# A change to a kernel

A Trainium2 kernel in raw Bass. Each change is traced through the code before it is run; then its result is given, and at the end why.

## The inputs

The reference program's inputs, by name, type and shape:

~~~text
x: float32 [8, 256, 128]
ctx_1024: float32 [8, 64, 128]
mask_SxS2_if1: int32 [256, 64]
mask_BxS2_bk0: bool [8, 64]
L0_xattn_w_sim: float32 [384]
L0_xattn_b_sim: float32 [1]
L0_xattn_W_qv: float32 [512, 128]
L0_xattn_b_qv: float32 [128]
L0_ffn_gate_w: float32 [128, 8]
L0_ffn_gate_b: float32 [8]
L0_ffn_w1: float32 [8, 128, 512]
L0_ffn_b1: float32 [8, 512]
L0_ffn_w2: float32 [8, 512, 128]
L0_ffn_b2: float32 [8, 128]
L1_xattn_Wq: float32 [128, 128]
L1_xattn_bq: float32 [128]
L1_xattn_Wk: float32 [128, 128]
L1_xattn_bk: float32 [128]
L1_xattn_Wv: float32 [128, 128]
L1_xattn_bv: float32 [128]
L1_xattn_Wo: float32 [128, 128]
L1_xattn_bo: float32 [128]
L1_ffn_bn_gamma: float32 [128]
L1_ffn_bn_beta: float32 [128]
L1_ffn_w_q: float32 [2048, 128]
L1_ffn_keys_p: float32 [8, 32, 2, 128]
L1_ffn_down: float32 [8192, 128]
L1_ffn_up: float32 [8192, 128]
L2_xattn_q_w: float32 [128, 128]
L2_xattn_q_b: float32 [128]
L2_xattn_kv_w: float32 [128, 256]
L2_xattn_kv_b: float32 [256]
L2_xattn_proj_w: float32 [128, 128]
L2_xattn_proj_b: float32 [128]
L2_ffn_router_w0: float32 [128, 32]
L2_ffn_wg0: float32 [32, 128, 64]
L2_ffn_wu0: float32 [32, 128, 64]
L2_ffn_wd0: float32 [32, 64, 128]
L2_ffn_router_w1: float32 [128, 32]
L2_ffn_wg1: float32 [32, 128, 64]
L2_ffn_wu1: float32 [32, 128, 64]
L2_ffn_wd1: float32 [32, 64, 128]
L3_xattn_Wq: float32 [128, 1024]
L3_xattn_bq: float32 [1024]
L3_xattn_Wk: float32 [128, 1024]
L3_xattn_bk: float32 [1024]
L3_xattn_Wv: float32 [128, 1024]
L3_xattn_bv: float32 [1024]
L3_xattn_Wo: float32 [1024, 128]
L3_xattn_bo: float32 [128]
L3_xattn_ln_gamma: float32 [128]
L3_xattn_ln_beta: float32 [128]
L3_ffn_gate_w: float32 [64, 128]
L3_ffn_gate_bias: float32 [64]
L3_ffn_We_gate: float32 [64, 128, 64]
L3_ffn_We_up: float32 [64, 128, 64]
L3_ffn_We_down: float32 [64, 64, 128]
L3_ffn_Ws_gate: float32 [128, 64]
L3_ffn_Ws_up: float32 [128, 64]
L3_ffn_Ws_down: float32 [64, 128]
~~~

## The kernel

This version passes the check below. Parts that the changes do not touch are left out, as marked.

~~~python
from contextlib import ExitStack
import concourse.bass as bass
from concourse import mybir
F32 = mybir.dt.float32
F32R = mybir.dt.float32r
BF16 = mybir.dt.bfloat16
I32 = mybir.dt.int32
U32 = mybir.dt.uint32
U8 = mybir.dt.uint8
ALU = mybir.AluOpType
ACT = mybir.ActivationFunctionType
AX = mybir.AxisListType
P = 128
D = 128
B, S, C = 8, 256, 64
T = B * S
NT = T // P
BLK = 512
NB = T // BLK
TPB = BLK // P
H = 16
HC = H * C
# ... lines 23 to 40 left out
    def settle(self, ins):
        self.mark(ins)
        self.wait()
# ... lines 44 to 58 left out
COLS = {}
ROWS = {}
def _place(table, names):
    at = 0
# ... lines 63 to 70 left out
class Core:
# ... lines 72 to 79 left out
        self.XN = sb("XN", [P, NT, D])
        self.XT = sb("XT", [P, T])
        self.RA = sb("RA", [P, 12288])
        self.RB = sb("RB", [P, 16384])
        self.RC = sb("RC", [P, 8448])
        self.RW = sb("RW", [P, 4096])
        self.identf = sb("identf", [P, P])
# ... lines 87 to 92 left out
        self.before = sb("before", [P, G3 * G3])
        self.gates = sb("gates", [P, 2 * E2 + E3])
        self.eps = sb("eps", [P, 1])
        self.cols = sb("cols", [P, NCOLS])
        self.rows = sb("rows", [P, NROWS])
        self.ctxT = sb("ctxT", [P, B * C])
# ... lines 99 to 101 left out
        self.PS = ctx.enter_context(nc.psum_tensor("PS", [P, 8, BLK], F32))
        self.PB = self.PS[:].bitcast(BF16)
    def rounded(self, name, region, at, width, partitions=P):
# ... lines 105 to 114 left out
    def col(self, name, k=0):
        at, _ = COLS[name]
        return self.cols[:, at + k:at + k + 1]
    def row(self, name):
        at, width = ROWS[name]
        return self.rows[:, at:at + width]
def over(ap, axis, n):
    ap = ap.unsqueeze(axis)
    shape = list(ap.shape)
    shape[axis] = n
    return ap.broadcast_to(shape)
# ... lines 126 to 133 left out
        self.xt_ready = k.sem(f"{name}_xt_ready")
# ... lines 135 to 139 left out
def norm_vector(dve, k, nm, own, loaded=None, between=None):
    st, mom = k.stats, k.mom
    mean2, dif, m2, difsq, var, mean, std, rstd = (mom[:, j, :] for j in range(8))
    if not nm.counted:
        for t in range(NT):
            if loaded and t % TPB == 0:
                dve.wait_ge(loaded[t // TPB], 16)
            own.mark(dve.bn_stats(st[:, t, :], nm.src[:, t, :]))
        own.wait()
    own.mark(dve.tensor_tensor(mean2, st[:, :, 1], st[:, :, 4], ALU.add))
    own.mark(dve.tensor_tensor(dif, st[:, :, 1], st[:, :, 4], ALU.subtract))
    own.settle(dve.tensor_tensor(m2, st[:, :, 2], st[:, :, 5], ALU.add))
    own.mark(dve.tensor_scalar(mean, mean2, 0.5, None, ALU.mult))
    own.settle(dve.scalar_tensor_tensor(difsq, dif, D / 4.0, dif, ALU.mult, ALU.mult))
    dve.tensor_tensor(var, difsq, m2, ALU.add).then_inc(nm.var_ready, 1)
    if between:
        between()
    dve.wait_ge(nm.std_ready, 1)
    own.settle(dve.reciprocal(rstd, std))
    for t in range(NT):
        dve.tensor_scalar(k.XN[:, t, :], nm.src[:, t, :], mean[:, t:t + 1], rstd[:, t:t + 1],
                          ALU.subtract, ALU.mult).then_inc(nm.xn_ready, 1)
def norm_scalar(act, k, nm, first=None, high=None):
    act.wait_ge(nm.var_ready, 1)
    act.activation(k.mom[:, 6, :], k.mom[:, 4, :], ACT.Sqrt, bias=k.eps[:, 0:1],
                   scale=1.0 / D).then_inc(nm.std_ready, 1)
# ... lines 166 to 174 left out
    def __init__(self, k, name, src, region, at, counted=False):
# ... lines 176 to 186 left out
def norm_tensor(pe, k, nm, behind=None):
    for t in range(NT):
        pe.wait_ge(nm.xn_ready, t + 1)
        mm = pe.transpose(k.PS[:, t // TPB, bass.ts(t % TPB, P)], k.XN[:, t, :], k.identf[:])
# ... lines 191 to 196 left out
def setup(k):
# ... lines 198 to 204 left out
    k.l2f_loaded, k.l3x_loaded = k.lasting_sem("l2f_loaded"), k.lasting_sem("l3x_loaded")
# ... lines 206 to 219 left out
    with nc.Block() as block:
        @block.sync
        def _(sp):
# ... lines 223 to 226 left out
        def _(pool):
# ... lines 228 to 265 left out
    own.settle(pool.affine_select(out=k.identb[:], in_=k.identb[:], compare_op=ALU.not_equal, fill=1.0, base=0,
                                  pattern=[[-1, P]], channel_multiplier=1))
    pool.wait_ge(k.zeroed, 3)
    own.settle(pool.affine_select(out=k.head16[:], in_=k.head16[:], compare_op=ALU.is_ge, fill=0.0, base=0,
                                  pattern=[[-(P // H), H]], channel_multiplier=1))
    own.settle(pool.affine_select(out=k.head16[:], in_=k.head16[:], compare_op=ALU.is_ge, fill=0.0,
                                  base=P // H - 1, pattern=[[P // H, H]], channel_multiplier=-1))
# ... lines 273 to 277 left out
    own.settle(pool.affine_select(out=k.before[:], in_=k.before[:], compare_op=ALU.is_gt, fill=0.0, base=0,
                                  pattern=[[1, G3], [-1, G3]], channel_multiplier=0))
class Pieces:
    def __init__(self, k, name, region, at, pieces, rows=P):
# ... lines 282 to 292 left out
    def pair(self, at, width=P):
        return self.cut(at, width)[1:]
class Split:
# ... lines 296 to 298 left out
    def round(self, act, span):
        whole, high, rest = span
        act.activation(rest, whole, ACT.Copy).then_inc(self.rounded, 1)
    def subtract(self, pool, n, span):
        whole, high, rest = span
# ... lines 304 to 306 left out
    def finish(self, act, n, span):
        whole, high, rest = span
# ... lines 309 to 312 left out
    for _ in range(times):
        pe.matmul(k.PS[:, bank, 0:P], k.identf[:], k.identf[:], start=True, stop=True)
def similarity_attention(k):
    nc, PS, RB = k.nc, k.PS, k.RB
    nm = Norm(k, "l0x", k.X)
# ... lines 318 to 326 left out
    max_ready, shifted, exped = k.sem("l0x_max_ready"), k.sem("l0x_shifted"), k.sem("l0x_exped")
# ... lines 328 to 350 left out
    SIM, MT, BC, HC = 4, 6, 6, 7
    sim_ps = PS[:, SIM:SIM + 2, :].rearrange("p a (t c) -> p (a t) c", c=C)
    q2 = qmax.rearrange("p (b j) -> p j b", j=2)
    with nc.Block() as block:
        @block.sync
        def _(sp):
            loads(sp, k)
        @block.gpsimd
        def _(pool):
# ... lines 360 to 372 left out
        def _(dve):
# ... lines 374 to 424 left out
        def _(act):
# ... lines 426 to 436 left out
            for q in range(NB):
                act.wait_ge(at_turned, q + 1)
                act.activation(AT[:, bass.ts(q, BLK)], PS[0:C, q, :], ACT.Copy).then_inc(at_ready, 1)
            for q in range(NB):
                act.wait_ge(hq_done, q + 1)
                act.wait_ge(f3_ready, q + 1)
                act.activation(HQ[:, bass.ts(q, BLK)], PS[:, q, :], ACT.Copy).then_inc(hq_ready, 1)
# ... lines 444 to 450 left out
        def _(pe):
# ... lines 452 to 454 left out
            for t in range(NT):
                b = t // 2
                if t % TPB == 0:
                    pe.wait_ge(nm.xt_ready, t // TPB + 1)
# ... lines 459 to 506 left out
    def __init__(self, gate, up, down, bias=0.0, spread=None, fresh=True):
        self.gate, self.up, self.down, self.bias = gate, up, down, bias
        self.spread, self.fresh = spread, fresh
        self.rows = gate[0].shape[1]
# ... lines 511 to 524 left out
        self.first, self.jobs, self.needs = first, jobs, needs
# ... lines 526 to 528 left out
class Experts:
    GATE, UP, ACC, TURN = 0, 2, 6, 7
    def __init__(self, k, name, passes, func, nm, ring, later=None):
        self.k, self.passes, self.func = k, passes, func
        self.nm, self.XH, self.XL, self.later = nm, nm.XH, nm.XL, later
        region, at = ring
# ... lines 535 to 546 left out
        self.out_added = k.sem(f"{name}_out_added")
# ... lines 548 to 556 left out
        rest = k.rounded(f"{name}_hid_rest", "RB", 5 * BLK, 5 * BLK)
# ... lines 558 to 596 left out
def experts_tensor(pe, e, r, extra=None):
    k, K, PS = e.k, e.K, e.k.PS
    def down(j, c, st):
        pe.wait_ge(e.hidden_ready, j * K + c + 1)
        rows = slice(0, st.rows)
# ... lines 602 to 607 left out
    def block(j, i, g, steps, before):
# ... lines 609 to 614 left out
        for c, st in enumerate(steps):
# ... lines 616 to 620 left out
            product3(pe, PS[0:st.rows, e.GATE + c % e.gates, :], st.gate, x, True, True).then_inc(e.gate_ready, 1)
            if st.up is not None:
# ... lines 623 to 625 left out
                product3(pe, PS[0:st.rows, e.UP + c % 2, :], st.up, x, True, True).then_inc(e.up_ready, 1)
# ... lines 627 to 649 left out
def experts_scalar(act, e, r):
    PS, K = e.k.PS, e.K
    def copy_sum(blocks):
        act.wait_ge(e.down_done, blocks * K)
        act.activation(e.OT, PS[:, e.ACC, :], ACT.Copy).then_inc(e.acc_read, 1)
    def round_hidden(j, c, st):
        act.wait_ge(e.weighted, j * K + c + 1)
        wait_user(act, e.down_done, e.slot_user(j, c))
        act.activation(e.HIGH[c][0:st.rows, :], e.HID[c][0:st.rows, :], ACT.Copy).then_inc(e.rounded, 1)
    def block(j, i, g, steps, before):
        for c, st in enumerate(steps):
# ... lines 661 to 664 left out
            act.activation(gate, gate, e.func, bias=st.bias).then_inc(e.acted, 1)
# ... lines 666 to 680 left out
def experts_vector(dve, e, count=True):
    k, PS, K = e.k, e.k.PS, e.K
    place = lambda slots, c, st: slots[c][0:st.rows, :]
    def add_sum(block, i):
        dve.wait_ge(e.out_turned, block)
        x = k.X[:, bass.ts(i, TPB), :].rearrange("p t d -> p (t d)")
        dve.tensor_tensor(x, x, PS[:, e.TURN, :], ALU.add).then_inc(e.out_added, 1)
# ... lines 688 to 691 left out
    def block(j, i, g, steps, before):
        for c, st in enumerate(steps):
            m = j * K + c
            rows = slice(0, st.rows)
# ... lines 696 to 699 left out
            if st.up is not None:
# ... lines 701 to 705 left out
                else:
                    dve.tensor_tensor(product, factor, up, ALU.mult).then_inc(e.multiplied, 1)
# ... lines 708 to 711 left out
            dve.tensor_tensor(place(e.HID, c, st), factor, PS[rows, e.GATE + c % e.gates, :],
                              ALU.mult).then_inc(e.weighted, 1)
# ... lines 714 to 721 left out
def experts_sync(sp, e, r, between=None):
    k = e.k
    for q in range(NB):
        sp.wait_ge(r.wt_ready, q + 1)
        sp.dma_start(r.kept[:, bass.ts(q, BLK)], r.WT[:, bass.ts(q, BLK)]).then_inc(r.kept_ready[q], 16)
    for at, (g, i, c, n) in enumerate(e.spread_steps()):
# ... lines 728 to 733 left out
        rows = over(r.kept[first:first + count, bass.ts(i, BLK)], 0, P // count)
        sp.dma_start(e.ring[n % SLOTS], rows).then_inc(e.spread_loaded[n % SLOTS], 16)
        if between and n == 9:
            between(g * NB + i)
def experts_gpsimd(pool, e):
    def block(j, i, g, steps, before):
        for c, st in enumerate(steps):
            pool.wait_ge(e.rounded, j * e.K + c + 1)
            wait_user(pool, e.down_done, e.slot_user(j, c))
            hid, high, rest = (slots[c][0:st.rows, :] for slots in (e.HID, e.HIGH, e.REST))
            pool.tensor_tensor(rest, hid, high, ALU.subtract).then_inc(e.hidden_ready, 1)
# ... lines 745 to 748 left out
class Route:
    LOGITS, TURN = 4, 4
    def __init__(self, k, name, experts, groups):
        self.k, self.E, self.G, self.R = k, experts, groups, NT * groups
        n = NT * groups * experts
        RB = k.RB
        self.rows = lambda at: RB[:, at:at + n].rearrange("p (r e) -> p r e", e=experts)
        self.L, self.W, self.T1, self.T2 = (self.rows(at) for at in (0, 1024, 2048, 3072))
        self.top = RB[:, 5632:5632 + 8 * self.R].rearrange("p (r j) -> p r j", j=8)
        self.at = RB[:, 5888:5888 + 8 * self.R].bitcast(U32).rearrange("p (r j) -> p r j", j=8)
# ... lines 759 to 761 left out
        self.kept = k.nc.dram_tensor(f"{name}_kept", (groups * experts, T), F32, kind="Internal").ap()
        self.kept_ready = [k.sem(f"{name}_kept_ready{q}") for q in range(NB)]
        self.logits_ready = k.sem(f"{name}_logits_ready")
        self.shifted = k.sem(f"{name}_route_shifted")
# ... lines 766 to 770 left out
def route_logits(pe, k, r, nm, gate, b):
    w = r.G * r.E
    pe.wait_ge(nm.xt_ready, b + 1)
    for t in range(TPB * b, TPB * (b + 1)):
        mm = pe.matmul(r.logits[:, bass.ts(t, w)], k.XT[:, bass.ts(t, P)], gate, start=True, stop=True)
    if b == NB - 1:
        mm.then_inc(r.logits_ready, 1)
def route_top2(dve, k, r, own, bias, renormalise):
# ... lines 779 to 787 left out
    dve.tensor_tensor(r.W, r.L, r.top[:, :, 0:1].broadcast_to([P, r.R, r.E]), ALU.subtract).then_inc(r.shifted, 1)
# ... lines 789 to 804 left out
    dve.tensor_tensor(r.W, r.W, over(r.rz, 2, r.E), ALU.mult).then_inc(r.w_ready, 1)
def route_exp(act, r):
    act.wait_ge(r.shifted, 1)
# ... lines 808 to 812 left out
        mm = pe.transpose(k.PS[0:r.G * r.E, r.TURN + t // TPB, bass.ts(t % TPB, P)], w, k.identf[:])
        if t % TPB == TPB - 1:
            mm.then_inc(r.w_turned, 1)
def route_store(act, k, r):
    for q in range(NB):
        act.wait_ge(r.w_turned, q + 1)
        act.activation(r.WT[:, bass.ts(q, BLK)], k.PS[0:r.G * r.E, r.TURN + q, :], ACT.Copy).then_inc(r.wt_ready, 1)
def gelu_experts(k):
    nm, r = SplitNorm(k, "l0f", k.X, "RB", 8320, counted=True), Route(k, "l0f", E0, 1)
# ... lines 822 to 829 left out
    with k.nc.Block() as block:
        @block.sync
        def _(sp):
            experts_sync(sp, ex, r)
        @block.gpsimd
        def _(pool):
# ... lines 836 to 838 left out
        def _(dve):
# ... lines 840 to 844 left out
        def _(act):
# ... lines 846 to 850 left out
        def _(pe):
# ... lines 852 to 854 left out
def narrow_attention(k, n, wa, mask, per_tile, before=None, ahead=None):
    nc, PS, RB = k.nc, k.PS, k.RB
    nm = Norm(k, f"l{n}x", k.X, counted=(n == 1))
    s = lambda what: k.sem(f"l{n}x_{what}")
    vec, gps, bv_loaded = s("vector"), s("gpsimd"), s("bv_loaded")
    v_ready, v_biased, v_placed, k_ready, k_placed = s("v_ready"), s("v_biased"), s("v_placed"), s("k_ready"), s("k_placed")
    bk_masked, q_ready, q_stored, biased = s("bk_masked"), s("q_ready"), s("q_stored"), s("biased")
    score_ready, shifted, exped, p_turned, p_stored = s("score_ready"), s("shifted"), s("exped"), s("p_turned"), s("p_stored")
    pv_ready, scaled, out_ready, out_added = s("pv_ready"), s("scaled"), s("out_ready"), s("out_added")
    wq, wk, wv, wo = (wa[:, m, :] for m in range(4))
# ... lines 865 to 867 left out
    QT = RB[:, 6144:8192]
    SS = [RB[:, 8192 + HC * r:8192 + HC * (r + 1)] for r in range(4)]
    PT = [RB[:, 12288 + HC * r:12288 + HC * (r + 1)] for r in range(2)]
# ... lines 871 to 876 left out
    TURN, PV, OUT, KB = 4, 6, 7, 7
    score = [PS[:, 2 * r:2 * r + 2, :].rearrange("p a f -> p (a f)") for r in range(2)]
    turn_ps = PS[:, TURN:TURN + 2, :].rearrange("p a f -> p (a f)")
    v_ps = turn_ps.rearrange("p (b t e) -> p b t e", b=B, t=4)
    heads = lambda a: a.rearrange("p (h c) -> p h c", c=C)
    scale = (D // H) ** -0.5
    with nc.Block() as block:
        @block.sync
        def _(sp):
            sp.dma_start(bv, k.dram[f"bv{n}"].broadcast_to([P, D])).then_inc(bv_loaded, 16)
# ... lines 887 to 889 left out
        def _(dve):
            own = Tally(dve, vec)
            dve.tensor_scalar(masked_bk, k.head8[:], k.col(f"bk{n}"), None, ALU.mult).then_inc(bk_masked, 1)
            norm_vector(dve, k, nm, own)
            dve.wait_ge(bv_loaded, 16)
            dve.wait_ge(v_ready, B)
            for h in range(2):
                half = slice(h * B // 2, (h + 1) * B // 2)
                dve.tensor_tensor(Vb[:, half].rearrange("p b t e -> p b (t e)"),
                                  v_ps[:, half].rearrange("p b t e -> p b (t e)"), over(bv, 1, B // 2),
                                  ALU.add).then_inc(v_biased, 1)
            dve.wait_ge(nm.xn_ready, NT)
            dve.tensor_tensor(k.X[:], k.X[:], over(k.row(f"bo{n}"), 1, NT), ALU.add).then_inc(biased, 1)
            def normalise(t):
# ... lines 904 to 907 left out
                dve.tensor_tensor(oT[t % 2], rec[t % 2], PS[:, PV, 0:P], ALU.mult).then_inc(scaled, 1)
            def add_out(t):
# ... lines 910 to 912 left out
                dve.tensor_tensor(k.X[:, t, :], k.X[:, t, :], PS[:, OUT, 0:D], ALU.add).then_inc(out_added, 1)
            for t in range(NT):
                dve.wait_ge(score_ready, t + 1)
# ... lines 916 to 918 left out
                dve.tensor_tensor(heads(SS[t % 4]), heads(score[t % 2]), over(top[t % 2], 2, C),
                                  ALU.subtract).then_inc(shifted, 1)
# ... lines 921 to 934 left out
        def _(act):
            act.wait_ge(bk_masked, 1)
            act.wait_ge(k_ready, 1)
            for h in range(H // 2):
                act.activation(Kh[:, :, h, :], PS[:, KB, :].rearrange("p (b c) -> p b c", b=B), ACT.Identity,
                               bias=masked_bk[:, h:h + 1], scale=k.head8[:, h:h + 1]).then_inc(k_placed, 1)
            act.wait_ge(nm.var_ready, 1)
            act.activation(k.mom[:, 6, :], k.mom[:, 4, :], ACT.Sqrt, bias=k.eps[:, 0:1],
                           scale=1.0 / D).then_inc(nm.std_ready, 1)
            act.preload_act_table(ACT.Exp)
            def store_x(q):
                act.wait_ge(nm.xt_turned, q + 1)
                act.activation(k.XT[:, bass.ts(q, BLK)], PS[:, q, :], ACT.Copy).then_inc(nm.xt_ready, 1)
            def store_q(q):
                act.wait_ge(q_ready, q + 1)
                act.activation(QT[:, bass.ts(q, BLK)], PS[:, PV + q % 2, :], ACT.Identity,
                               bias=k.col(f"bq{n}")).then_inc(q_stored, 1)
# ... lines 952 to 956 left out
            def exp(t):
                act.wait_ge(shifted, t + 1)
                act.activation(SS[t % 4], SS[t % 4], ACT.Exp, scale=scale).then_inc(exped, 1)
# ... lines 960 to 965 left out
            for t in range(NT):
# ... lines 967 to 969 left out
                act.activation(PT[t % 2], turn_ps, ACT.Copy).then_inc(p_stored, 1)
# ... lines 971 to 977 left out
        def _(pool):
            k.clear_last(pool)
            pool.wait_ge(nm.xn_ready, NT)
            for h in range(2):
                half = slice(h * B // 2, (h + 1) * B // 2)
                pool.wait_ge(v_biased, h + 1)
                for u in range(2):
                    m = over(over(k.vmask[:, u, :], 1, 4), 1, B // 2)
                    pool.tensor_tensor(V[:, half, :, u, :], Vb[:, half], m, ALU.mult).then_inc(v_placed, 1)
# ... lines 987 to 990 left out
        def _(pe):
            pe.wait_ge(k.att_loaded, 64)
            pe.wait_ge(k.masks_made, 2)
            pe.matmul(PS[:, KB, :], wk, k.ctxT[:], start=True, stop=True).then_inc(k_ready, 1)
            for b in range(B):
# ... lines 996 to 998 left out
                mm.then_inc(v_ready, 1)
            def make_q(q):
                pe.wait_ge(nm.xt_ready, q + 1)
                if q == 1:
                    pe.wait_ge(k_placed, H // 2)
                if q >= 2:
                    pe.wait_ge(q_stored, q - 1)
                pe.matmul(PS[:, PV + q % 2, :], wq, k.XT[:, bass.ts(q, BLK)], start=True,
                          stop=True).then_inc(q_ready, 1)
            norm_tensor(pe, k, nm, behind=make_q)
            def scores(t):
                b = t // 2
                pe.wait_ge(q_stored, t // TPB + 1)
                if t >= 2:
                    pe.wait_ge(shifted, t - 1)
                for h in range(2):
                    rows = slice(64 * h, 64 * h + 64)
                    pe.matmul(score[t % 2][:, bass.ts(h, BLK)], QT[rows, bass.ts(t, P)], Kf[rows, b, :], start=True,
                              stop=False)
                for h in range(2):
                    m = mask[:, t % 2, :] if per_tile else mask[:, b, :]
                    mm = pe.matmul(heads(score[t % 2][:, bass.ts(h, BLK)]), k.identb[:], over(m, 1, H // 2),
                                   start=False, stop=True)
                mm.then_inc(score_ready, 1)
            def turn(t):
                pe.wait_ge(exped, t + 1)
                if t >= 1:
                    pe.wait_ge(p_stored, t)
# ... lines 1027 to 1029 left out
            def values(t):
                pe.wait_ge(p_stored, t + 1)
# ... lines 1032 to 1043 left out
            def output(t):
                pe.wait_ge(scaled, t + 1)
                if t >= 1:
                    pe.wait_ge(out_added, t)
                pe.matmul(PS[:, OUT, 0:D], oT[t % 2], wo, start=True, stop=True).then_inc(out_ready, 1)
            for q in range(NB):
                pe.wait_ge(nm.xt_ready, q + 1)
# ... lines 1051 to 1054 left out
            pe.wait_ge(q_stored, NB)
# ... lines 1056 to 1068 left out
def product_keys(k):
    nc, PS, RA, RB, RC = k.nc, k.PS, k.RA, k.RB, k.RC
    nm = Norm(k, "l1f", k.X, counted=True)
# ... lines 1072 to 1078 left out
    m_ready, out_ready, out_added = s("m_ready"), s("out_ready"), s("out_added")
# ... lines 1080 to 1093 left out
    mv, bstd, brstd, scale, shift, tmp = (k.mom[:, j, 0:2] for j in range(6))
    OUT, SP, Z, WF = 6, 7, 6, 7
# ... lines 1096 to 1100 left out
    with nc.Block() as block:
        @block.vector
        def _(dve):
            own = Tally(dve, vec)
            norm_vector(dve, k, nm, own)
            for q in range(NB):
                dve.wait_ge(nm.xt_ready, q + 1)
# ... lines 1108 to 1114 left out
            dve.tensor_tensor(shift[:, 0:1], k.col("beta"), tmp[:, 0:1], ALU.subtract).then_inc(bn_ready, 1)
# ... lines 1116 to 1127 left out
            def weigh(n, r, q):
# ... lines 1129 to 1132 left out
                dve.tensor_tensor(M[r].rearrange("p (c t) -> p c t", c=8), gt.rearrange("p (c t) -> p c t", c=8),
                                  zT[:, :, bass.ts(n, P)], ALU.mult).then_inc(m_ready, 1)
            def add_out(n):
                dve.wait_ge(out_ready, n + 1)
                dve.tensor_tensor(k.X[:, n, :], k.X[:, n, :], PS[:, OUT, 0:D], ALU.add).then_inc(out_added, 1)
            def step(n, t, q):
# ... lines 1139 to 1144 left out
                for h in range(NH):
                    dve.wait_ge(sig_ready, n * NH + h + 1)
                    dve.scalar_tensor_tensor(A[h], A[h], v8[:, h, 7:8], SG[h % 2], ALU.is_ge,
                                             ALU.mult).then_inc(g_ready, 1)
# ... lines 1149 to 1160 left out
        def _(act):
            act.wait_ge(wf_ready, 1)
            act.activation(Wf, PS[:, WF, :], ACT.Copy).then_inc(wf_stored, 1)
            norm_scalar(act, k, nm)
            act.wait_ge(bn_var, 1)
            act.activation(bstd[:, 0:1], mv[:, 1:2], ACT.Sqrt, bias=k.eps[:, 0:1]).then_inc(bn_std, 1)
            act.wait_ge(bn_ready, 1)
            def gelu(m, c, q):
                act.wait_ge(z_ready, m + 1)
                act.activation(zT[:, c, bass.ts(q, BLK)], PS[:, Z + c % 2, :], ACT.Gelu).then_inc(z_stored, 1)
            def batch_normed(n, r):
                if known(n, 2):
                    act.wait_ge(s_ready, n - 1)
                act.activation(xb[r], k.XT[:, bass.ts(n, P)], ACT.Identity, bias=shift[:, 0:1],
                               scale=scale[:, 0:1]).then_inc(xb_ready, 1)
            def store_s(n, r):
# ... lines 1177 to 1179 left out
                act.activation(Ssb[r], PS[:, SP, :], ACT.Copy).then_inc(s_stored, 1)
# ... lines 1181 to 1205 left out
        def _(pool):
            k.clear_last(pool)
            def step(n, t, q):
                r = t % 2
                pool.wait_ge(s_stored, n + 1)
                for h in range(NH):
                    if known(n, 1):
                        pool.wait_ge(g_turned, (n - 1) * NH + h + 1)
                    pool.tensor_tensor(*pair_scores(r, h), ALU.add).then_inc(added, 1)
            run_tiles(pool, step)
        @block.tensor
        def _(pe):
# ... lines 1218 to 1223 left out
            pe.wait_ge(nm.xt_ready, NB)
# ... lines 1225 to 1241 left out
            def output(n, r):
                pe.wait_ge(m_ready, n + 1)
                if known(n, 1):
                    pe.wait_ge(out_added, n)
# ... lines 1246 to 1249 left out
            def step(n, t, q):
# ... lines 1251 to 1254 left out
                if not last:
                    if known(n, 2):
                        pe.wait_ge(out_added, n - 1)
# ... lines 1258 to 1275 left out
def attention_2(k):
    def load(sp):
        sp.wait_ge(k.l0f_loaded, 48)
        for g in range(2):
            for n, m in enumerate("gud"):
                sp.dma_start(k.RA[:, 6144 * g + 2048 * n:6144 * g + 2048 * (n + 1)],
                             k.dram[f"w{m}2_{g}"]).then_inc(k.l2f_loaded, 16)
# ... lines 1283 to 1287 left out
def silu_experts(k):
    nm, r = SplitNorm(k, "l2f", k.X, "RB", 8320, counted=True), Route(k, "l2f", E2, 2)
# ... lines 1290 to 1294 left out
    def jobs(j, i, g, c):
# ... lines 1296 to 1301 left out
    for g, w in enumerate((k.l2f_first, second)):
        passes.append([Step(*(w.pair(m * n + c * P) for m in range(3)), spread=(E2 * g + 2 * c, 2))
# ... lines 1304 to 1306 left out
    with k.nc.Block() as block:
        @block.sync
        def _(sp):
            def load(j):
                if j == NB:
                    sp.wait_ge(ex.acc_read, NB)
                    for n, m in enumerate("qkvo"):
                        sp.dma_start(k.RA[:, bass.ts(n, 1024)], k.dram[f"w{m}3"]).then_inc(k.l3x_loaded, 16)
            sp.wait_ge(k.l2f_loaded, 96)
            experts_sync(sp, ex, r, between=load)
        @block.gpsimd
        def _(pool):
# ... lines 1319 to 1321 left out
        def _(dve):
# ... lines 1323 to 1327 left out
        def _(act):
# ... lines 1329 to 1333 left out
        def _(pe):
            norm_tensor(pe, k, nm, behind=lambda b: route_logits(pe, k, r, nm, k.gates[:, 0:2 * E2], b))
            experts_tensor(pe, ex, r)
class PostNorm:
    def __init__(self, k):
        self.k, self.nm, self.shifted = k, Norm(k, "l3y", k.XN, turn=False, counted=True), k.sem("l3y_shifted")
    def vector(self, dve, own, out_added):
        k = self.k
        dve.wait_ge(out_added, NT)
        norm_vector(dve, k, self.nm, own)
        dve.wait_ge(self.nm.xn_ready, NT)
        own.settle(dve.tensor_tensor(k.XN[:], k.XN[:], over(k.row("ln_gamma"), 1, NT), ALU.mult))
        dve.wait_ge(self.shifted, 1)
        dve.tensor_tensor(k.X[:], k.X[:], k.XN[:], ALU.add)
    def scalar(self, act):
        norm_scalar(act, self.k, self.nm)
    def gpsimd(self, pool):
        k = self.k
        pool.tensor_tensor(k.X[:], k.X[:], over(k.row("ln_beta"), 1, NT), ALU.add).then_inc(self.shifted, 1)
def attention_3(k):
    nc, PS, RA, RB, RW = k.nc, k.PS, k.RA, k.RB, k.RW
# ... lines 1355 to 1379 stand in the diff
        @block.sync
        def _(sp):
            sp.wait_ge(k.keys_loaded, 64)
            sp.wait_ge(k.att_loaded, 64)
            sp.dma_start(k.RC[:, 0:4096], k.dram["wg3"]).then_inc(k.l3f_loaded, 16)
            sp.dma_start(k.RC[:, 4096:8192], k.dram["wu3"]).then_inc(k.l3f_loaded, 16)
            sp.dma_start(k.RC[:, 8192:8256], k.dram["wgs3"]).then_inc(k.l3f_loaded, 16)
            sp.dma_start(k.RC[:, 8256:8320], k.dram["wus3"]).then_inc(k.l3f_loaded, 16)
            sp.dma_start(k.RC[0:FH, 8320:8448], k.dram["wds3"]).then_inc(k.l3f_loaded, 16)
            sp.wait_ge(out_added, NT)
            sp.dma_start(k.RB[:, 12288:16384], k.dram["wd3"]).then_inc(k.l3d_loaded, 16)
# ... lines 1391 to 1397 stand in the diff
            def add_out(t):
# ... lines 1399 to 1405 stand in the diff
                dve.reciprocal(rec[t % 4], tot[t % 4]).then_inc(summed, 1)
            for t in range(NT):
                dve.wait_ge(score_ready, t + 1)
                if t >= 4:
                    dve.wait_ge(p_turned, t - 3)
# ... lines 1411 to 1420 stand in the diff
                    add_out(t - 3)
                if t >= 4:
                    own.mark(count_tile(dve, k, k.XN, t - 4, out_added, t - 3, None))
            total(NT - 1)
            for t in range(NT - 3, NT):
                add_out(t)
                own.mark(count_tile(dve, k, k.XN, t - 1, out_added, t, None))
            own.settle(count_tile(dve, k, k.XN, NT - 1, out_added, NT, None))
            post.vector(dve, own, out_added)
        @block.scalar
        def _(act):
            act.wait_ge(nm.var_ready, 1)
# ... lines 1433 to 1474 stand in the diff
                act.activation(PT, turn_ps, ACT.Copy).then_inc(p_stored, 1)
                if t + 2 < NT:
                    exp(t + 2)
                    ahead.round(act, ahead.span((t + 2) // 4, (t + 2) % 4))
                ahead.finish(act, t, ahead.span(t // 4, t % 4))
            post.scalar(act)
        @block.gpsimd
        def _(pool):
            k.clear_last(pool)
            for t in range(NT):
                pool.wait_ge(summed, t + 1)
                pool.tensor_tensor(heads(SS[t % 4]), heads(SS[t % 4]), over(rec[t % 4], 2, C),
                                   ALU.mult).then_inc(normed, 1)
                ahead.subtract(pool, t, ahead.span(t // 4, t % 4))
            post.gpsimd(pool)
# ... lines 1490 to 1534 stand in the diff
                pe.wait_ge(normed, t + 1)
                if t >= 1:
                    pe.wait_ge(p_stored, t)
                for c in range(8):
                    mm = pe.transpose(turn_ps[:, bass.ts(c, P)], SS[t % 4][:, bass.ts(c, P)], k.identf[:])
# ... lines 1540 to 1575 stand in the diff
def route_grouped(dve, k, r, own):
    full = lambda a: a.rearrange("p r e -> p (r e)")
    tokens = lambda a: full(a).rearrange("p (t e) -> p t e", e=E3)
    groups = lambda a: full(a).rearrange("p (g e) -> p g e", e=GE)
    four = lambda a: full(a).rearrange("p (t g h) -> p t g h", g=G3, h=G3)
    small = k.RB[:, 8320:8320 + 8 * NT * G3].rearrange("p (n g) -> p n g", n=8)
    total, rank, low = (small[:, n, :] for n in range(3))
    pg = lambda a: a.rearrange("p (t g) -> p t g", g=G3)
    dve.wait_ge(r.exped, 1)
    own.settle(dve.tensor_tensor(tokens(r.L), tokens(r.W), over(k.row("gate_bias"), 1, NT), ALU.add))
    def halves(a):
        pairs = a.rearrange("p (m two) -> p m two", two=2)
# ... lines 1588 to 1599 left out
    own.settle(dve.tensor_tensor(total, best, second, ALU.add))
    mine, others = over(pg(total), 3, G3), over(pg(total), 2, G3)
    own.mark(dve.tensor_tensor(four(r.T1), others, mine, ALU.is_gt))
    own.settle(dve.tensor_tensor(four(r.T2), others, mine, ALU.is_equal))
    own.settle(dve.tensor_tensor(full(r.T2).rearrange("p (t n) -> p t n", t=NT),
                                 full(r.T2).rearrange("p (t n) -> p t n", t=NT), over(k.before[:], 1, NT), ALU.mult))
    own.settle(dve.tensor_tensor(full(r.T1), full(r.T1), full(r.T2), ALU.add))
    own.settle(dve.tensor_reduce(rank, groups(r.T1), AX.X, ALU.add))
    own.settle(dve.tensor_scalar(low, rank, TG - 0.5, FAR, ALU.is_gt, ALU.mult))
    own.settle(dve.tensor_tensor(groups(r.T1), groups(r.L), over(low, 2, GE), ALU.add))
# ... lines 1610 to 1616 left out
    own.settle(dve.tensor_tensor(full(r.W), full(r.W), full(r.T1), ALU.mult))
    z, rz = r.z[:, 0:NT], r.rz[:, 0:NT]
    own.settle(dve.tensor_reduce(z, tokens(r.W), AX.X, ALU.add))
    own.settle(dve.tensor_scalar(z, z, 1e-20, None, ALU.add))
    own.settle(dve.reciprocal(rz, z))
    own.settle(dve.tensor_scalar(rz, rz, 2.5, None, ALU.mult))
    dve.tensor_tensor(tokens(r.W), tokens(r.W), over(rz, 2, E3), ALU.mult).then_inc(r.w_ready, 1)
def grouped_experts(k):
    nm, r = SplitNorm(k, "l3f", k.X, "RA", 5376), Route(k, "l3f", E2, 2)
    n = E3 * FH
    tail = Pieces(k, "l3f_tail", "RC", 7168, [(1024, "RA", 0)])
    down = Pieces(k, "l3f_down", "RB", 12288, [(n, "RA", 1024)])
    own_in = Pieces(k, "l3f_own_in", "RC", 2 * n, [(2 * FH, "RA", 5120)])
    own_down = Pieces(k, "l3f_own_down", "RC", 2 * n + 2 * FH, [(D, "RA", 5248)], FH)
    pair = lambda at: k.l3f_first.pair(at) if at < 7168 else tail.pair(at - 7168)
# ... lines 1632 to 1639 left out
    def jobs(j, i, g, c):
# ... lines 1641 to 1645 left out
    with k.nc.Block() as block:
        @block.sync
        def _(sp):
            ov = k.out.rearrange("b (j p) d -> p (b j) d", p=P)
            def store(q):
                sp.wait_ge(ex.out_added, q + 1)
# ... lines 1652 to 1660 left out
        def _(pool):
# ... lines 1662 to 1665 left out
        def _(dve):
# ... lines 1667 to 1671 left out
        def _(act):
# ... lines 1673 to 1681 left out
        def _(pe):
# ... lines 1683 to 1693 left out
def layouts(v):
# ... lines 1695 to 1697 left out
    pairs = lambda w: c(w.reshape(-1, 2, D, FH).transpose(2, 0, 3, 1).reshape(D, -1))
    pairs_down = lambda w: c(w.reshape(-1, 2, FH, D).transpose(2, 1, 0, 3).reshape(P, -1))
    ctx = v["ctx_1024"]
    a["x"] = c(v["x"].reshape(T, D))
    a["ctxT"] = c(ctx.reshape(B * C, D).T)
    a["ctxK"] = c(ctx.transpose(1, 0, 2))
    a["Wqv"] = c(v["L0_xattn_W_qv"].reshape(4, D, D).transpose(1, 0, 2))
    a["w1_0"] = c(v["L0_ffn_w1"].transpose(1, 0, 2))
    a["w2_0"] = c(v["L0_ffn_w2"].reshape(E0, K0, P, D).transpose(2, 0, 1, 3))
# ... lines 1707 to 1709 left out
    kv = v["L2_xattn_kv_w"]
    a["wa2"] = c(np.stack([v["L2_xattn_q_w"], kv[:, :D], kv[:, D:], v["L2_xattn_proj_w"]], axis=1))
    a["bv1"] = c(v["L1_xattn_bv"].reshape(1, D))
    a["bv2"] = c(v["L2_xattn_kv_b"][D:].reshape(1, D))
    a["mask1"] = c(v["mask_SxS2_if1"].reshape(2, P, C).transpose(1, 0, 2))
    a["mask2"] = c(v["mask_BxS2_bk0"].reshape(1, B * C)).view(np.int32)
    a["w_q"] = c(v["L1_ffn_w_q"].reshape(2 * NH, P, D).transpose(1, 0, 2).reshape(P, 2 * NH * D))
    a["keysT"] = c(v["L1_ffn_keys_p"].transpose(3, 2, 0, 1).reshape(P, 2 * NH * NK))
    a["downT"] = c(v["L1_ffn_down"][:NE].T)
    a["up"] = c(v["L1_ffn_up"][:NE].reshape(NE // P, P, D).transpose(1, 0, 2).reshape(P, NE // P * D))
    for g in range(2):
        a[f"wg2_{g}"] = pairs(v[f"L2_ffn_wg{g}"])
# ... lines 1722 to 1728 stand in the diff
    a["wu3"] = pairs(v["L3_ffn_We_up"])
    a["wd3"] = pairs_down(v["L3_ffn_We_down"])
    a["gw3"] = c(v["L3_ffn_gate_w"].T)
    a["wgs3"] = c(v["L3_ffn_Ws_gate"])
    a["wus3"] = c(v["L3_ffn_Ws_up"])
    a["wds3"] = c(v["L3_ffn_Ws_down"])
    col = lambda z: z.reshape(-1, P).T
    kb = v["L2_xattn_kv_b"]
    a["cols"] = c(np.concatenate([col(z) for z in (
        v["L0_xattn_w_sim"], v["L0_ffn_b1"].reshape(-1), v["L1_xattn_bq"], v["L1_xattn_bk"],
        v["L1_ffn_bn_gamma"], v["L1_ffn_bn_beta"], v["L2_xattn_q_b"], kb[:D], v["L3_xattn_bq"],
        v["L3_xattn_bk"], v["L3_xattn_bv"])], axis=1))
    a["rows"] = c(np.concatenate([v["L0_xattn_b_qv"], v["L1_xattn_bo"], v["L2_xattn_proj_b"], v["L3_xattn_bo"],
# ... lines 1742 to 1744 left out
def kernel(**inputs):
# ... lines 1746 to 1754 left out
    out = nc.dram_tensor("out_x", (B, S, D), _mybir.dt.float32, kind="ExternalOutput").ap()
# ... lines 1756 to 1758 left out
~~~

## The check

Each version is built for the chip and then run in the instruction-level simulator with its race detector on. The run must end, and the outputs must be finite and agree with the reference within bounds. A version can fail by a data race, a semaphore race, a deadlock, NaN or inf, wrong values, a read of memory that it has not written, or a refusal by the build. The simulator fills memory that was never written with NaN and refuses most reads of bytes that still belong to an earlier tile.

## Change 1, to the kernel above

~~~diff
--- before.py
+++ after.py
@@ -1355,25 +1355,28 @@
     nm, post = Norm(k, "l3x", k.X, counted=True), PostNorm(k)
     s = lambda what: k.sem(f"l3x_{what}")
     vec, biased = s("vector"), s("biased")
-    v_ready, v_stored, k_ready, k_stored = s("v_ready"), s("v_stored"), s("k_ready"), s("k_stored")
-    vw_ready, vw_stored = s("vw_ready"), (s("vw_stored_scalar"), s("vw_stored_vector"))
-    q_ready, q_stored, score_ready, shifted = s("q_ready"), s("q_stored"), s("score_ready"), s("shifted")
+    folded, rest_made = s("query_weights_folded"), s("rest_made")
+    k_ready, k_stored = s("k_ready"), s("k_stored")
+    m_ready, m_stored = s("m_ready"), (s("m_stored_scalar"), s("m_stored_vector"))
+    v_ready, v_stored, vw_ready, vw_stored = s("v_ready"), s("v_stored"), s("vw_ready"), s("vw_stored")
+    score_ready, shifted = s("score_ready"), s("shifted")
     exped, summed, normed, p_turned, p_stored = s("exped"), s("summed"), s("normed"), s("p_turned"), s("p_stored")
     out_ready, out_added = s("out_ready"), s("out_added")
     wq, wk, wv, wo = (RA[:, bass.ts(n, 1024)].rearrange("p (c m) -> p c m", c=8) for n in range(4))
     KT = RB[:, 0:4096].rearrange("p (c n) -> p c n", c=8)
     VT = RB[:, 4096:8192].rearrange("p (c n) -> p c n", c=8)
     VW = RB[:, 8192:16384].rearrange("p (b j d) -> p b j d", b=B, d=D)
-    QT = [RA[:, 4096 + 2048 * r:6144 + 2048 * r].rearrange("p (c q) -> p c q", c=8) for r in range(2)]
-    SS = [RA[:, 1024:2048], RA[:, 2048:3072], RW[:, 0:HC], RW[:, HC:2 * HC]]
+    VW_unit = RB[:, 8192:16384].rearrange("p (b h i f) -> p b i h f", b=B, h=2, i=2)
+    MK = [RA[:, 4096:8192].rearrange("p (c n) -> p c n", c=8), KT]
+    SS = [RA[:, 1024:2048], RA[:, 0:1024], RW[:, 0:HC], RW[:, HC:2 * HC]]
     PT = RW[:, 2 * HC:3 * HC]
     top, tot, rec = ([RW[:, at + H * r:at + H * (r + 1)] for r in range(4)] for at in (3584, 3648, 3712))
-    TURN, OUT, Q = 4, 6, 7
+    rest = RW[:, 3776:3777]
+    TURN, OUT = 4, 6
     pair = lambda n: PS[:, n:n + 2, :].rearrange("p a f -> p (a f)")
-    score, turn_ps, vw_ps = [pair(0), pair(2)], pair(TURN), [pair(4), pair(6)]
+    score, turn_ps = [pair(0), pair(2)], pair(TURN)
+    vw_ps, out_ps = PS[:, 6:8, 0:2 * D], [PS[:, OUT, (2 + r) * D:(3 + r) * D] for r in range(2)]
     heads = lambda a: a.rearrange("p (h c) -> p h c", c=C)
-    JOBS = 4
-    query_bank = lambda b, j: 6 + j % 2 if b < 2 else Q
     k.l3f_first = Pieces(k, "l3f_first", "RC", 0, [(3584, "RA", 8192), (3584, "RD", 0)])
     ahead = Ahead(k, "l3f_first", [k.l3f_first.cut(at, 1792) for at in range(0, 7168, 1792)], 448, k.l3f_loaded, 80)
     with nc.Block() as block:
@@ -1391,7 +1394,17 @@
         @block.vector
         def _(dve):
             own = Tally(dve, vec)
-            norm_vector(dve, k, nm, own)
+            def fold_queries():
+                dve.wait_ge(k.l3x_loaded, 64)
+                own.settle(dve.tensor_tensor(wq[:, :, 1:D], wq[:, :, 1:D], over(wq[:, :, 0], 2, D - 1),
+                                             ALU.subtract))
+                at, _ = COLS["bq3"]
+                dve.tensor_copy(wq[:, :, 0], k.cols[:, at:at + 8]).then_inc(folded, 1)
+                dve.tensor_scalar(rest, k.identf[:, 0:1], -1.0, 1.0, ALU.mult, ALU.add).then_inc(rest_made, 1)
+            norm_vector(dve, k, nm, own, between=fold_queries)
+            for c in range(8):
+                dve.wait_ge(m_ready, c + 1)
+                dve.tensor_copy(MK[1][:, c, :], PS[:, 3 + 2 * (c % 2), :]).then_inc(m_stored[1], 1)
             dve.wait_ge(nm.xt_turned, NB)
             dve.wait_ge(nm.xn_ready, NT)
             dve.tensor_tensor(k.XN[:], k.XN[:], over(k.row("bo3"), 1, NT), ALU.add).then_inc(biased, 1)
@@ -1399,7 +1412,7 @@
                 dve.wait_ge(out_ready, t + 1)
                 if t == 0:
                     dve.wait_ge(biased, 1)
-                dve.tensor_tensor(k.XN[:, t, :], k.XN[:, t, :], PS[:, OUT, 0:D], ALU.add).then_inc(out_added, 1)
+                dve.tensor_tensor(k.XN[:, t, :], k.XN[:, t, :], out_ps[t % 2], ALU.add).then_inc(out_added, 1)
             def total(t):
                 dve.wait_ge(exped, t + 1)
                 own.settle(dve.tensor_reduce(tot[t % 4], heads(SS[t % 4]), AX.X, ALU.add))
@@ -1411,10 +1424,6 @@
                 own.settle(dve.tensor_reduce(top[t % 4], heads(score[t % 2]), AX.X, ALU.max))
                 dve.tensor_tensor(heads(SS[t % 4]), heads(score[t % 2]), over(top[t % 4], 2, C),
                                   ALU.subtract).then_inc(shifted, 1)
-                if t < 2:
-                    for b in ((1,), (3, 5, 7))[t]:
-                        dve.wait_ge(vw_ready, b + 1)
-                        dve.tensor_copy(VW[:, b].rearrange("p j d -> p (j d)"), vw_ps[1]).then_inc(vw_stored[1], 1)
                 if t >= 1:
                     total(t - 1)
                 if t >= 3:
@@ -1433,42 +1442,44 @@
             act.activation(k.mom[:, 6, :], k.mom[:, 4, :], ACT.Sqrt, bias=k.eps[:, 0:1],
                            scale=1.0 / D).then_inc(nm.std_ready, 1)
             act.preload_act_table(ACT.Exp)
+            def store_m(c):
+                act.wait_ge(m_ready, c + 1)
+                act.activation(MK[0][:, c, :], PS[:, 2 + 2 * (c % 2), :], ACT.Copy).then_inc(m_stored[0], 1)
             for c in range(8):
-                act.wait_ge(v_ready, c + 1)
-                act.activation(VT[:, c, :], PS[:, 4 + c % 2, :], ACT.Identity,
-                               bias=k.col("bv3", c)).then_inc(v_stored, 1)
                 act.wait_ge(k_ready, c + 1)
                 act.activation(KT[:, c, :], PS[:, 6 + c % 2, :], ACT.Identity,
                                bias=k.col("bk3", c)).then_inc(k_stored, 1)
+                if c >= 1:
+                    store_m(c - 1)
+            store_m(7)
+            act.wait_ge(rest_made, 1)
             for q in range(NB):
                 act.wait_ge(nm.xt_turned, q + 1)
-                act.activation(k.XT[:, bass.ts(q, BLK)], PS[:, q, :], ACT.Copy).then_inc(nm.xt_ready, 1)
-            def store_q(b, j):
-                act.wait_ge(q_ready, b * JOBS + j + 1)
-                for c in range(2):
-                    ins = act.activation(QT[b % 2][:, 2 * j + c, :], PS[:, query_bank(b, j), bass.ts(c, S)],
-                                         ACT.Identity, bias=k.col("bq3", 2 * j + c))
-                ins.then_inc(q_stored, 1)
+                act.activation(k.XT[:, bass.ts(q, BLK)], PS[:, q, :], ACT.Identity, bias=k.identf[:, 0:1],
+                               scale=rest).then_inc(nm.xt_ready, 1)
+            def store_v(c):
+                act.wait_ge(v_ready, c + 1)
+                act.activation(VT[:, c, :], PS[:, 4 + c % 4, :], ACT.Identity,
+                               bias=k.col("bv3", c)).then_inc(v_stored, 1)
+            def store_vw(n):
+                act.wait_ge(vw_ready, n + 1)
+                act.activation(VW_unit[:, n // 2, n % 2], vw_ps, ACT.Copy).then_inc(vw_stored, 1)
             def exp(t):
                 act.wait_ge(shifted, t + 1)
                 act.activation(SS[t % 4], SS[t % 4], ACT.Exp, scale=64 ** -0.5).then_inc(exped, 1)
-            for j in range(JOBS):
-                store_q(0, j)
-            for b in range(0, B, 2):
-                act.wait_ge(vw_ready, b + 1)
-                act.activation(VW[:, b].rearrange("p j d -> p (j d)"), vw_ps[0], ACT.Copy).then_inc(vw_stored[0], 1)
-                if b == 2:
+            for c in range(8):
+                store_v(c)
+                if c == 3:
                     exp(0)
             exp(1)
-            for j in range(JOBS):
-                store_q(1, j)
+            for n in range(2):
+                store_vw(n)
             act.wait_ge(ahead.loaded, ahead.count)
             for t in range(2):
                 ahead.round(act, ahead.span(0, t))
             for t in range(NT):
-                if t // 2 + 2 < B:
-                    for j in (2 * (t % 2), 2 * (t % 2) + 1):
-                        store_q(t // 2 + 2, j)
+                if t + 2 < 2 * B:
+                    store_vw(t + 2)
                 act.wait_ge(p_turned, t + 1)
                 if t >= 1:
                     act.wait_ge(out_ready, t)
@@ -1490,45 +1501,47 @@
         @block.tensor
         def _(pe):
             pe.wait_ge(k.l3x_loaded, 64)
+            def query_keys(c):
+                pe.wait_ge(k_stored, c + 1)
+                if c == 0:
+                    pe.wait_ge(folded, 1)
+                if c >= 2:
+                    for m in range(2):
+                        pe.wait_ge(m_stored[m], c - 1)
+                for h in range(2):
+                    rows = slice(64 * h, 64 * h + 64)
+                    mm = pe.matmul(PS[:, 2 + 2 * (c % 2) + h, :], wq[rows, c, :], KT[rows, c, :], start=True, stop=True)
+                mm.then_inc(m_ready, 1)
             for c in range(8):
-                if c >= 2:
-                    pe.wait_ge(v_stored, c - 1)
-                pe.matmul(PS[:, 4 + c % 2, :], wv[:, c, :], k.ctxT[:], start=True, stop=True).then_inc(v_ready, 1)
                 if c >= 2:
                     pe.wait_ge(k_stored, c - 1)
                 pe.matmul(PS[:, 6 + c % 2, :], wk[:, c, :], k.ctxT[:], start=True, stop=True).then_inc(k_ready, 1)
+                if c >= 1:
+                    query_keys(c - 1)
+            query_keys(7)
+            for m in range(2):
+                pe.wait_ge(m_stored[m], 7)
             norm_tensor(pe, k, nm)
-            def make_q(b, j):
-                if b == 0 and j >= 2:
-                    pe.wait_ge(q_stored, j - 1)
-                if b == 1 and j >= 2:
-                    pe.wait_ge(q_stored, JOBS + j - 1)
-                if b >= 2:
-                    pe.wait_ge(q_stored, b * JOBS + j)
-                for c in range(2):
-                    mm = pe.matmul(PS[:, query_bank(b, j), bass.ts(c, S)], wq[:, 2 * j + c, :],
-                                   k.XT[:, bass.ts(b, S)], start=True, stop=True)
-                mm.then_inc(q_ready, 1)
             def scores(t):
-                b = t // 2
                 if t >= 2:
                     pe.wait_ge(shifted, t - 1)
-                for c in range(8):
-                    pe.wait_ge(q_stored, b * JOBS + c // 2 + 1)
-                    for h in range(2):
-                        rows = slice(64 * h, 64 * h + 64)
-                        mm = pe.matmul(score[t % 2][:, BLK * h + C * c:BLK * h + C * (c + 1)],
-                                       QT[b % 2][rows, c, bass.ts(t % 2, P)], KT[rows, c, bass.ts(b, C)],
-                                       start=True, stop=True)
+                for h in range(2):
+                    mm = pe.matmul(score[t % 2][:, bass.ts(h, BLK)], k.XT[:, bass.ts(t, P)],
+                                   MK[h][:, :, bass.ts(t // 2, C)], start=True, stop=True)
                 mm.then_inc(score_ready, 1)
-            def fold(b):
-                if b >= 2:
-                    pe.wait_ge(vw_stored[b % 2], b // 2)
-                for jj in range(4):
+            def value(c):
+                if c >= 4:
+                    pe.wait_ge(v_stored, c - 3)
+                pe.matmul(PS[:, 4 + c % 4, :], wv[:, c, :], k.ctxT[:], start=True, stop=True).then_inc(v_ready, 1)
+            def fold(n):
+                b, i = n // 2, n % 2
+                if n >= 1:
+                    pe.wait_ge(vw_stored, n)
+                for jj in range(2):
                     for h in range(2):
                         for half in range(2):
-                            rows, j, c = slice(64 * h, 64 * h + 64), 4 * h + jj, 2 * jj + half
-                            mm = pe.matmul(vw_ps[b % 2][64 * half:64 * half + 64, bass.ts(j, D)],
+                            rows, c = slice(64 * h, 64 * h + 64), 4 * i + 2 * jj + half
+                            mm = pe.matmul(vw_ps[64 * half:64 * half + 64, h, bass.ts(jj, D)],
                                            VT[rows, c, bass.ts(b, C)], wo[rows, c, :], start=True, stop=True)
                 mm.then_inc(vw_ready, 1)
             def turn(t):
@@ -1540,36 +1553,30 @@
                 mm.then_inc(p_turned, 1)
             def output(t):
                 pe.wait_ge(p_stored, t + 1)
-                if t >= 1:
-                    pe.wait_ge(out_added, t)
+                pe.wait_ge(vw_stored, 2 * (t // 2) + 2)
+                if t >= 2:
+                    pe.wait_ge(out_added, t - 1)
                 for j in range(8):
-                    mm = pe.matmul(PS[:, OUT, 0:D], PT[:, bass.ts(j, P)], VW[:, t // 2, j, :],
+                    mm = pe.matmul(out_ps[t % 2], PT[:, bass.ts(j, P)], VW[:, t // 2, j, :],
                                    start=(j == 0), stop=(j == 7))
                 mm.then_inc(out_ready, 1)
-            pe.wait_ge(k_stored, 8)
-            pe.wait_ge(nm.xt_ready, 1)
-            for j in range(JOBS):
-                make_q(0, j)
+            for m in range(2):
+                pe.wait_ge(m_stored[m], 8)
+            pe.wait_ge(nm.xt_ready, 2)
+            scores(0)
             pe.wait_ge(nm.xt_ready, NB)
-            fold(0)
-            scores(0)
             scores(1)
-            pe.wait_ge(q_stored, JOBS)
-            for b in range(1, B):
-                fold(b)
-            for m in range(2):
-                pe.wait_ge(vw_stored[m], B // 2)
-            for j in range(JOBS):
-                make_q(1, j)
+            for c in range(8):
+                value(c)
+            pe.wait_ge(v_stored, 8)
+            for n in range(2):
+                fold(n)
             for t in range(NT):
                 if t + 2 < NT:
                     scores(t + 2)
-                jobs = (2 * (t % 2), 2 * (t % 2) + 1) if t // 2 + 2 < B else ()
-                for j in jobs[:1]:
-                    make_q(t // 2 + 2, j)
+                if t + 2 < 2 * B:
+                    fold(t + 2)
                 turn(t)
-                for j in jobs[1:]:
-                    make_q(t // 2 + 2, j)
                 if t >= 1:
                     output(t - 1)
             output(NT - 1)
@@ -1722,7 +1729,8 @@
         a[f"wu2_{g}"] = pairs(v[f"L2_ffn_wu{g}"])
         a[f"wd2_{g}"] = pairs_down(v[f"L2_ffn_wd{g}"])
     a["router2"] = c(np.concatenate([v["L2_ffn_router_w0"], v["L2_ffn_router_w1"]], axis=1))
-    for m in "qkv":
+    a["wq3"] = c(v["L3_xattn_Wq"].reshape(D, 8, P).transpose(2, 1, 0).reshape(P, 8 * D))
+    for m in "kv":
         a[f"w{m}3"] = c(v[f"L3_xattn_W{m}"])
     a["wo3"] = c(v["L3_xattn_Wo"].reshape(8, P, D).transpose(1, 0, 2).reshape(P, 8 * D))
     a["wg3"] = pairs(v["L3_ffn_We_gate"])
~~~

### Trace

1. Hunks in order.
- Declarations: semaphores `folded`, `rest_made`, `m_ready`, `m_stored[0..1]`, one `vw_stored`; `MK[0]` = RA 4096:8192, `MK[1]` = `KT` (RB 0:4096); `SS[1]` moves to RA 0:1024 (`wq`); `rest` = RW column 3776; `vw_ps` = banks 6 and 7, columns 0:256; `out_ps[r]` = bank 6, columns 256:384 and 384:512.
- Vector: `fold_queries` rewrites `wq` and writes `rest`; eight copies from banks 3/5 into `MK[1]`.
- `add_out` reads `out_ps[t % 2]`.
- Vector's `VW` copies removed.
- Scalar: `store_m` from banks 2/4; XT stores gain bias and scale; `store_v` from banks 4..7; `store_vw` from `vw_ps`, once per loop trip; `store_q` removed.
- Tensor: `query_keys` into banks 2..5; `scores` from XT and `MK`; `value`; `fold(n)` for 16 units.
- `output` writes `out_ps[t % 2]`, waits `vw_stored` and `out_added >= t - 1`; new prologue.
- Host: `wq3` transposed.

2. `fold_queries`. The subtract reads `wq[:, :, 0]` broadcast and is settled before `tensor_copy` overwrites column 0. `query_keys(0)` waits `folded >= 1`. `rest` is 1 − identf[:, 0], so 0 on partition 0 and 1 elsewhere, and scalar waits `rest_made >= 1` before using it. XT row 0 becomes 1. Normalised features sum to zero, so x0 = −Σ xd, which justifies subtracting column 0 from the rest; row 0 then carries `bq3`. Column 3776 lies past `rec` (3712 + 64). The algebra holds, and all operands are fp32 in SBUF.

3. Can the prologue deadlock? Tensor: k0, k1, `query_keys(0)` (needs `k_stored >= 1`, `folded`), k2 (needs `k_stored >= 1`), and so on. Scalar first waits `var_ready`, raised before `between()`, then stores K0, K1, `store_m(0)`. `query_keys(2)` needs `m_stored[1] >= 1`, which vector gives after `norm_vector`, and that needs, besides `l3x_loaded`, only `std_ready` from scalar's first activation. No cycle forms.

4. `MK[1]` aliases `KT`. Vector overwrites `KT[:, c, :]` after `m_ready >= c + 1`, raised by the last matmul of `query_keys(c)`; matmuls complete in program order per the Trainium skill, "PSUM — Partial Sum Buffer". Later `query_keys` read other chunks. The two row-tile matmuls go to different banks (2/3 or 4/5), and bank reuse at c ≥ 2 waits both `m_stored >= c - 1`. The alias is ordered.

5. `norm_tensor` writes banks 0..3. Banks 2/3 were last read for c = 6, covered by `m_stored[m] >= 7`. Banks 4/5 (c = 7) are next written by `value`, after `m_stored[m] >= 8`. `scores(0)` writes banks 0/1 after `xt_ready >= 2`; `scores(1)` writes 2/3 after `xt_ready >= 4`. `value(2)`, `value(3)` write banks 6/7, whose K stores were covered by `k_stored >= 8` in `query_keys(7)`. `fold(0)` follows `v_stored >= 8`, which also frees banks 4/5 for `turn(0)`. `SS[1]` over `wq` is first written at t = 1 after `score_ready >= 2`, later than every `query_keys`. These close.

6. Layout of `VW_unit`. With f = 256, `fold` puts head 2c + h, c = 4i + 2jj + half, in `vw_ps[.., h, ts(jj, D)]`; stored at index h, i, f this gives j = 4h + 2i + jj, equal to the old j = 4h + jj' with c = 2jj' + half. `output(t)` waits `vw_stored >= 2(t//2) + 2`: t = 0 needs 2, t = 15 needs 16, and 2 + 14 stores supply 16. Indices agree.

7. Bank 6 in the steady loop now has three users: tensor writes (`fold` columns 0:256, `output` columns 256:512), scalar reads (`store_vw`), vector reads (`add_out`), all on 128 partitions. The Trainium skill, "PSUM — Partial Sum Buffer", states that two different engines on one bank and quadrant collide even at disjoint columns and even read against read. Each pair needs a semaphore chain.

8. Is `store_vw` ordered against `output`? Tensor order: trip 0: `scores(2)`, `fold(2)`, `turn(0)`; trip 1: `scores(3)`, `fold(3)`, `turn(1)`, `output(0)`; trip 2: `scores(4)`, `fold(4)`, `turn(2)`, `output(1)`. Scalar trip 1 begins with `store_vw(3)` after `vw_ready >= 4`. `output(0)` waits `p_stored >= 1` and `vw_stored >= 2`; `fold(3)` waited `vw_stored >= 3`, which covers `store_vw(2)` only. `turn(1)` waits `normed >= 2` and `p_stored >= 1`, both independent of `store_vw(3)`. Nothing makes `output(0)` wait for `store_vw(3)`, and `store_vw(3)` does not wait `out_ready`; scalar waits `out_ready >= t` only afterwards. So the tensor write of bank 6 columns 256:384 and the scalar read of bank 6 columns 0:256 are unordered. The same holds for `output(t - 1)` against `store_vw(t + 2)` at t = 7 (`output(6)` waits `vw_stored >= 8`, `fold(9)` waited 9, `store_vw(9)` raises 10) and at t = 13.

9. Is `add_out` ordered against `fold` and `output`? Vector trip t: waits `score_ready >= t + 1`, shifts, then `add_out(t - 3)`. `add_out(0)` runs in vector trip 3 after `out_ready >= 1`, reading columns 256:384. Tensor then continues with `scores(4)` (waits `shifted >= 3`, vector trip 2), `fold(4)` (waits `vw_stored >= 4`) writing bank 6, and `output(1)`, which for t = 1 has no `out_added` wait. The old `pe.wait_ge(out_added, t)` kept `output(t)` behind `add_out(t - 1)`; the new `t - 1` lets `output(t)` overlap `add_out(t - 1)` in the same bank at other columns. At the end, `output(15)` waits `out_added >= 14`, while `add_out(14)` reads bank 6 freely. `add_out(0)` is also unordered with scalar's `store_vw(3)`. Three more same-bank pairs stand open.

10. Byte-level reuse. `output(t)` rewrites the columns of `output(t - 2)` after `out_added >= t - 1`, which covers `add_out(t - 2)`. `fold(n)` rewrites `vw_ps` after `vw_stored >= n`. By address alone the accesses are ordered; only by bank are they not.

11. Written-bits. `fold` uses `start=True`, clearing bank 6's bits, but each `output` group of eight matmuls is issued without a `fold` inside it, so its sum is intact and cleared bits leave data readable. In `fold`, rows h = 0 and h = 1 go to banks 6 and 7, so row tiles never share a bank.

12. Loop deadlock. `fold(t + 2)` needs `store_vw(t + 1)`, issued at the start of scalar trip t − 1 behind `p_stored` of trip t − 2, which needs `turn(t - 2)` and `output(t - 3)`, both earlier on tensor. `output(t)` needs `add_out(t - 2)` in vector trip t + 1, needing `scores(t + 1)`, already issued. The waits resolve. `wv` (RA 2048:3072) no longer aliases an `SS` slot, so late `value` reads are safe. What else may hold RA 4096:8192 earlier sits partly in lines left out; `QT` occupied the same range.

13. Weighing. Values, indices and counts agree, and no deadlock appears. The fault is bank 6: from loop trip 1 on, tensor writes, scalar reads and vector reads of the same bank and quadrants have no semaphore chain between them, on nearly every trip, first `store_vw(3)` against `output(0)`. The missing order is structural on every schedule. A pass would need detection by address only. The forecast is a data race by PSUM bank conflict.

Verdict before the run: it fails with a data race (chance of passing: 30 in 100).

### Result

The version failed with a data race.

~~~text
PsumBankConflict: PSUM bank conflict (core 0): PE WRITE(PS) and the earlier Activation READ(PS) both use PSUM bank 6, partitions 0-31, and nothing orders them: the earlier instruction is Activation instruction #973 and engine PE is only synchronized with Activation instructions through #969.
Prior Instruction I-11060 : ACT Activation wait:S[l3x_vw_ready]>=4 out=[dt.float32@RB_set+9472:[[16384, 128], [512, 2], [1, 256]]] in=[dt.float32@PS_set+3072:[[4096, 128], [512, 2], [1, 256]], 0, 1, 0] func=ActivationFunctionType.Copy  update:S[l3x_vw_stored]++1
Current Instruction I-11476 :  PE Matmult wait:S[l3x_vw_stored]>=2 out=[dt.float32@PS_set+3328:[[4096, 128], [1, 128]]] in=[dt.float32@RB_set+8192:[[16384, 128], [1, 128]], dt.float32@RW_set+2048:[[4096, 128], [1, 128]]] start_tensor_calc=True stop_tensor_calc=False tile_size=(128, 128) tile_position=(0, 0) 
~~~

## Trying a fix

Steps 8 and 9 found it: PE's `output(0)`, waiting `l3x_vw_stored` >= 2, meets ACT's `store_vw(3)`, waiting `l3x_vw_ready` >= 4, in bank 6. Moving `vw_ps` onto the turn banks leaves banks 6 and 7 to PE and vector, and `out_ps` alternates between them, so `add_out` is cured too.

~~~diff
--- before.py
+++ after.py
@@ -1376,5 +1376,5 @@
     pair = lambda n: PS[:, n:n + 2, :].rearrange("p a f -> p (a f)")
     score, turn_ps = [pair(0), pair(2)], pair(TURN)
-    vw_ps, out_ps = PS[:, 6:8, 0:2 * D], [PS[:, OUT, (2 + r) * D:(3 + r) * D] for r in range(2)]
+    vw_ps, out_ps = PS[:, TURN:TURN + 2, 0:2 * D], [PS[:, OUT + r, 0:D] for r in range(2)]
     heads = lambda a: a.rearrange("p (h c) -> p h c", c=C)
     k.l3f_first = Pieces(k, "l3f_first", "RC", 0, [(3584, "RA", 8192), (3584, "RD", 0)])
@@ -1538,4 +1538,6 @@
                 if n >= 1:
                     pe.wait_ge(vw_stored, n)
+                if n >= 3:
+                    pe.wait_ge(p_stored, n - 2)
                 for jj in range(2):
                     for h in range(2):
@@ -1547,4 +1549,5 @@
             def turn(t):
                 pe.wait_ge(normed, t + 1)
+                pe.wait_ge(vw_stored, min(t + 3, 2 * B))
                 if t >= 1:
                     pe.wait_ge(p_stored, t)
~~~

`fold(t + 2)` waits for the copy of `turn(t - 1)`, and `turn(t)` waits for `store_vw(t + 2)`, capped at 16. Output banks alternate, so `out_added >= t - 1` frees the right one. The scalar copy needs only `output(t - 2)`, already issued, so no wait cycle appears. The remaining risks are a hidden wait in the left-out `ahead` code and wrong values, since the first run stopped before its outputs were compared. Chance of passing: 84 in 100.

The patched version passed the check.

The run confirms that the patch removes the conflict, with values in bounds; it was not run on a chip. It cures the fault. "The scalar copy needs only `output(t - 2)`" is false: that copy also follows `act.wait_ge(p_turned, t + 1)`, so it needs `turn(t - 1)`, already issued too. Given up are the overlap of `fold(t + 2)` with that copy and the overlap of `turn(t)` with `store_vw(t + 2)`. Ordering bank 6 by further waits in `fold` and `output` would be another place.

## Why change 1 failed

The deciding rule, from the message and from the Trainium skill, "PSUM — Partial Sum Buffer": accesses by two engines to one bank and quadrant need ordering even at disjoint columns. The earlier kernel finished every `VW` copy before the loop, through `pe.wait_ge(vw_stored[m], B // 2)`, and its `output(t)` waited `out_added >= t`.

By that page a chip is harmed when the two overlap: status 1004, and the read can return wrong data (not run on a chip).

The trace in hindsight. Step 8 decided it, with the bank rule of step 7, and its counts (2, 3, and 8, 9, 10 at t = 7) recount correctly. The result settles step 13's doubt: the checker goes by bank and quadrant, not by address only. The `add_out` pairs of step 9 follow from the printed waits, but the first run stopped before reporting them; the patched version lacks them, since `out_ps` alternates banks 6 and 7 and `vw_ps` leaves both. There `turn(t)` already waits for at least the count that `pe.wait_ge(vw_stored, 2 * (t // 2) + 2)` asks, so that line in `output` is now redundant. Step 12's remark on RA 4096:8192 rested partly on left-out lines and said so.

To carry over. When a change packs two PSUM buffers into different columns of one bank, list every engine that touches that bank and check, trip by trip, that each pair of different engines on the same quadrant is joined by a chain of semaphore waits whose counts cover the latest access, not only the last use of the same columns.
